# Counting the residual input load and the output-projection adds on one semaphore, and moving the wait that guards reuse of the attention-head buffers

A Trainium2 kernel in raw Bass, reviewed for correctness before it was run.

## The reference

~~~python
import numpy as np
import jax
import jax.numpy as jnp
def _softmax(x, axis=-1):
    return jax.nn.softmax(x, axis=axis)
def _gelu(x):
    return jax.nn.gelu(x, approximate=True)
def _silu(x):
    return jax.nn.silu(x)
def _sigmoid(x):
    return jax.nn.sigmoid(x)
def _layernorm(x, axis=-1, eps=1e-05):
    m = jnp.mean(x, axis=axis, keepdims=True)
    v = jnp.var(x, axis=axis, keepdims=True)
    return (x - m) / jnp.sqrt(v + eps)
def _scatter_add(tgt, idx, src, axis=0):
    return tgt.at[idx].add(src)
def _segment_sum(src, seg, n):
    return jax.ops.segment_sum(src, seg, n)
kernel_name = 'mk_decoder_postln_d1_seqx_r8_07e46f'
def setup_inputs(seed: int=0):
    np.random.seed(seed)
    _w = jnp.asarray
    def _rec_inputs():
        import jax
        import jax.numpy as jnp
        _rk = jax.random.key(seed)
        x = 7.22e-05 + 1 * jax.random.normal(jax.random.fold_in(_rk, 1), (4, 256, 256), jnp.float32)
        _lenS = 256 - jax.random.randint(jax.random.fold_in(_rk, 7), (4,), 0, max(1, 256 // 4) + 1, jnp.int32)
        _lenS2 = 256 - jax.random.randint(jax.random.fold_in(_rk, 8), (4,), 0, max(1, 256 // 4) + 1, jnp.int32)
        _ctx_1024P = jax.random.normal(jax.random.fold_in(_rk, 11), (4, 16, 128), jnp.float32)
        _ctx_1024c = jax.random.dirichlet(jax.random.fold_in(_rk, 511), 0.3 * jnp.ones((16,), jnp.float32), (4, 256))
        _ctx_1024t = jnp.einsum('bsk,bkd->bsd', _ctx_1024c, _ctx_1024P)
        _ctx_1024t = _ctx_1024t * jax.lax.rsqrt(jnp.mean(jnp.square(_ctx_1024t)) + 1e-12) * 0.953939
        ctx_1024 = 2.81802e-05 + 1.00001 * (_ctx_1024t + 0.3 * jax.random.normal(jax.random.fold_in(_rk, 611), (4, 256, 128), jnp.float32))
        return (x, ctx_1024)
    x, ctx_1024 = _rec_inputs()
    def _L0_attn_setup():
        import jax, jax.numpy as jnp
        import numpy as np
        D_MODEL = 256
        N_HEADS = 16
        HEAD_DIM = 128
        WINDOW = 64
        ROPE_BASE = 10000.0
        B, N = (2, 256)
        INNER = N_HEADS * HEAD_DIM
        def _rotate_half(t):
            t1, t2 = jnp.split(t, 2, axis=-1)
            return jnp.concatenate([-t2, t1], axis=-1)
        def _rope(q, k, offset=0):
            D = q.shape[-1]
            inv_freq = 1.0 / ROPE_BASE ** (jnp.arange(0, D, 2, dtype=jnp.float32) / D)
            pos = jnp.arange(q.shape[2], dtype=jnp.float32) + offset
            ang = pos[:, None] * inv_freq[None, :]
            cos = jnp.concatenate([jnp.cos(ang), jnp.cos(ang)], axis=-1)
            sin = jnp.concatenate([jnp.sin(ang), jnp.sin(ang)], axis=-1)
            q_r = q * cos + _rotate_half(q) * sin
            k_r = k * cos + _rotate_half(k) * sin
            return (q_r, k_r)
        key = jax.random.key(seed)
        k1, k2, k3 = jax.random.split(key, 3)
        x = jax.random.normal(k1, (B, N, D_MODEL), dtype=jnp.float32)
        w_qkv = jax.random.normal(k2, (3 * INNER, D_MODEL), dtype=jnp.float32) / np.sqrt(D_MODEL)
        w_o = jax.random.normal(k3, (D_MODEL, INNER), dtype=jnp.float32) / np.sqrt(INNER)
        return {'x': x, 'w_qkv': w_qkv, 'w_o': w_o}
    _L0_attn_all = _L0_attn_setup()
    _L0_attn_in = {k: v for k, v in _L0_attn_all.items() if k in ('w_qkv', 'w_o')}
    del _L0_attn_all
    def _L0_xattn_setup():
        import jax, jax.numpy as jnp
        import numpy as np
        key = jax.random.key(seed)
        ks = jax.random.split(key, 6)
        B, L, N, C, D = (8, 64, 256, 128, 128)
        return {'teacher_logits': jax.random.normal(ks[0], (B, L, N), dtype=jnp.float32), 'teacher_features': jax.random.normal(ks[1], (B, N, C), dtype=jnp.float32), 'Wq': jax.random.normal(ks[2], (D, C), dtype=jnp.float32) * (1.0 / np.sqrt(C)), 'bq': jnp.zeros((D,), dtype=jnp.float32), 'Wk': jax.random.normal(ks[3], (D, C), dtype=jnp.float32) * (1.0 / np.sqrt(C)), 'bk': jnp.zeros((D,), dtype=jnp.float32)}
    _L0_xattn_all = _L0_xattn_setup()
    _L0_xattn_in = {k: v for k, v in _L0_xattn_all.items() if k in ('Wq', 'bq', 'Wk', 'bk')}
    del _L0_xattn_all
    def _L0_ffn_setup():
        import jax, jax.numpy as jnp
        import numpy as np
        LORA_ALPHA = 16.0
        TOP_K = 2
        key = jax.random.key(seed)
        k_x, k_w, k_g, k_a, k_b = jax.random.split(key, 5)
        B, S, H, O, E, R = (2, 256, 256, 256, 8, 16)
        x = jax.random.normal(k_x, (B, S, H), dtype=jnp.float32)
        weight = jax.random.normal(k_w, (O, H), dtype=jnp.float32)
        gate_w = jax.random.normal(k_g, (E, H), dtype=jnp.float32) * 0.02
        A_w = jax.random.normal(k_a, (E, R, H), dtype=jnp.float32) * (1.0 / np.sqrt(H))
        B_w = jax.random.normal(k_b, (E, O, R), dtype=jnp.float32) * 0.01
        return {'x': x, 'weight': weight, 'gate_w': gate_w, 'A_w': A_w, 'B_w': B_w}
    _L0_ffn_all = _L0_ffn_setup()
    _L0_ffn_in = {k: v for k, v in _L0_ffn_all.items() if k in ('weight', 'gate_w', 'A_w', 'B_w')}
    del _L0_ffn_all
    return {'x': x, 'ctx_1024': ctx_1024, 'L0_attn_w_qkv': _L0_attn_in['w_qkv'], 'L0_attn_w_o': _L0_attn_in['w_o'], 'L0_xattn_Wq': _L0_xattn_in['Wq'], 'L0_xattn_bq': _L0_xattn_in['bq'], 'L0_xattn_Wk': _L0_xattn_in['Wk'], 'L0_xattn_bk': _L0_xattn_in['bk'], 'L0_ffn_weight': _L0_ffn_in['weight'], 'L0_ffn_gate_w': _L0_ffn_in['gate_w'], 'L0_ffn_A_w': _L0_ffn_in['A_w'], 'L0_ffn_B_w': _L0_ffn_in['B_w']}
def reference(x, ctx_1024, L0_attn_w_qkv, L0_attn_w_o, L0_xattn_Wq, L0_xattn_bq, L0_xattn_Wk, L0_xattn_bk, L0_ffn_weight, L0_ffn_gate_w, L0_ffn_A_w, L0_ffn_B_w):
    import jax
    import jax.numpy as jnp
    def _L0_attn_ref(x, w_qkv, w_o):
        import jax, jax.numpy as jnp
        import numpy as np
        D_MODEL = 256
        N_HEADS = 16
        HEAD_DIM = 128
        WINDOW = 64
        ROPE_BASE = 10000.0
        B, N = (2, 256)
        INNER = N_HEADS * HEAD_DIM
        def _rotate_half(t):
            t1, t2 = jnp.split(t, 2, axis=-1)
            return jnp.concatenate([-t2, t1], axis=-1)
        def _rope(q, k, offset=0):
            D = q.shape[-1]
            inv_freq = 1.0 / ROPE_BASE ** (jnp.arange(0, D, 2, dtype=jnp.float32) / D)
            pos = jnp.arange(q.shape[2], dtype=jnp.float32) + offset
            ang = pos[:, None] * inv_freq[None, :]
            cos = jnp.concatenate([jnp.cos(ang), jnp.cos(ang)], axis=-1)
            sin = jnp.concatenate([jnp.sin(ang), jnp.sin(ang)], axis=-1)
            q_r = q * cos + _rotate_half(q) * sin
            k_r = k * cos + _rotate_half(k) * sin
            return (q_r, k_r)
        Bq, Nq, _ = x.shape
        qkv = jnp.einsum('bnd,ed->bne', x, w_qkv)
        q, k, v = jnp.split(qkv, 3, axis=-1)
        def to_heads(t):
            return t.reshape(Bq, Nq, N_HEADS, HEAD_DIM).transpose(0, 2, 1, 3)
        q, k, v = (to_heads(q), to_heads(k), to_heads(v))
        q, k = _rope(q, k, offset=0)
        i = jnp.arange(Nq)[:, None]
        j = jnp.arange(Nq)[None, :]
        valid = (j > i - WINDOW) & (j <= i)
        scale = 1.0 / np.sqrt(HEAD_DIM)
        scores = jnp.einsum('bhnd,bhkd->bhnk', q, k) * scale
        scores = jnp.where(valid[None, None], scores, -jnp.inf)
        att = jax.nn.softmax(scores, axis=-1)
        out = jnp.einsum('bhnk,bhkd->bhnd', att, v)
        out = out.transpose(0, 2, 1, 3).reshape(Bq, Nq, INNER)
        y = jnp.einsum('bni,di->bnd', out, w_o)
        return y
    def _L0_xattn_ref(teacher_logits, teacher_features, Wq, bq, Wk, bk):
        import jax, jax.numpy as jnp
        import numpy as np
        query = jnp.einsum('bnc,dc->bnd', teacher_features, Wq) + bq
        key = jnp.einsum('bnc,dc->bnd', teacher_features, Wk) + bk
        energy = jnp.einsum('bnd,bmd->bnm', query, key)
        attention = jax.nn.softmax(energy, axis=-1)
        x_m = jnp.einsum('bln,bmn->blm', teacher_logits, attention)
        return x_m
    def _L0_ffn_ref(x, weight, gate_w, A_w, B_w):
        import jax, jax.numpy as jnp
        import numpy as np
        LORA_ALPHA = 16.0
        TOP_K = 2
        E = gate_w.shape[0]
        out = jnp.einsum('bsh,oh->bso', x, weight)
        logits = jnp.einsum('bsh,eh->bse', x, gate_w)
        probs = jax.nn.softmax(logits, axis=-1)
        topk_w, topk_idx = jax.lax.top_k(probs, TOP_K)
        topk_w = topk_w / jnp.sum(topk_w, axis=-1, keepdims=True)
        onehot = jax.nn.one_hot(topk_idx, E, dtype=x.dtype)
        cw = jnp.einsum('bsk,bske->bse', topk_w, onehot)
        t = jnp.einsum('bsh,erh->bser', x, A_w)
        t = t * cw[..., None]
        lora = jnp.einsum('bser,eor->bso', t, B_w)
        return out + LORA_ALPHA * lora
    x = _layernorm(x + _L0_attn_ref(x, L0_attn_w_qkv, L0_attn_w_o), axis=-1)
    x = _layernorm(x + _L0_xattn_ref(x, ctx_1024, L0_xattn_Wq, L0_xattn_bq, L0_xattn_Wk, L0_xattn_bk), axis=-1)
    x = _layernorm(x + _L0_ffn_ref(x, L0_ffn_weight, L0_ffn_gate_w, L0_ffn_A_w, L0_ffn_B_w), axis=-1)
    return x
_drawn_inputs = setup_inputs
def setup_inputs(seed=0):
    import zlib
    import numpy as np
    out = dict(_drawn_inputs(seed))
    spreads = {'L0_xattn_bq': (0.0, 0.1), 'L0_xattn_bk': (0.0, 0.1)}
    factors = {}
    for name, (base, spread) in spreads.items():
        noise = np.random.default_rng([zlib.crc32(name.encode()), seed]).standard_normal(out[name].shape)
        drawn = base * np.exp(spread * noise) if base else spread * noise
        out[name] = jnp.asarray(drawn.astype(out[name].dtype))
    for name, factor in factors.items():
        out[name] = (out[name] * factor).astype(out[name].dtype)
    return out
~~~

## The kernel before

This version passed the check below.

~~~python
from contextlib import ExitStack
import concourse.bass as bass
from concourse import mybir
F32 = mybir.dt.float32
F32R = mybir.dt.float32r
ALU = mybir.AluOpType
ACT = mybir.ActivationFunctionType
AX = mybir.AxisListType
P = 128
BATCH, SEQ, DM = 4, 256, 256
HEADS, HD, WINDOW = 16, 128, 64
CTX = 128
EXPERTS, RANK = 8, 16
LORA_ALPHA = 16.0
EPS = 1e-5
SCALE = float(HD) ** -0.5
TOK = BATCH * SEQ
KT = DM // P
TILES = TOK // P
GROUPS = HEADS // 2
SLOTS = 4
UNITS = GROUPS * SLOTS
PAIR = 2 * SEQ
S0 = SEQ // 2
S1 = SEQ - WINDOW
SW = S0 + S1
FW = DM + EXPERTS + EXPERTS * RANK
PIECE = 512
QK_H0, QK_H1, WV, WO = range(4)
def build(nc, x_nat, x_T, ctx_T, w_qk, w_v, w_o, xq_T, xk_T, x_bias, ffn_T, lora_bT,
          rope_cos, rope_sin, score_mask, identity, below, out):
    ctx = ExitStack()
    with ctx:
        def sb(name, shape, dt=F32):
            return ctx.enter_context(nc.sbuf_tensor(name, shape, dt))
        def bank(name):
            return ctx.enter_context(nc.psum_tensor(name, [P, 512], F32))
        def sem(name):
            return ctx.enter_context(nc.semaphore(name))
        x_hi = sb("x_hi", [P, KT, TOK], F32R)
        x_lo = sb("x_lo", [P, KT, TOK], F32R)
        acc = sb("acc", [P, TILES, DM])
        stage = sb("stage", [P, 4, PIECE])
        qk_hi = sb("qk_hi", [P, 2, 2, KT, HD], F32R)
        qk_lo = sb("qk_lo", [P, 2, 2, KT, HD], F32R)
        v_hi = sb("v_hi", [P, KT, HEADS * HD], F32R)
        v_lo = sb("v_lo", [P, KT, HEADS * HD], F32R)
        o_hi = sb("o_hi", [P, HEADS * DM], F32R)
        o_lo = sb("o_lo", [P, HEADS * DM], F32R)
        rope = sb("rope", [P, 4, PAIR])
        qr = sb("qr", [P, 2, PAIR])
        kr = sb("kr", [P, 2, PAIR])
        masked = sb("masked", [P, 2, SW])
        probs = sb("probs", [P, 2, S0 + SEQ])
        probs_T = sb("probs_T", [P, 2, SW])
        vals = sb("vals", [P, 2, 2, 2, 2 * HD])
        head_hi = sb("head_hi", [P, SLOTS, PAIR], F32R)
        head_lo = sb("head_lo", [P, SLOTS, PAIR], F32R)
        energy = sb("energy", [P, BATCH, 2, SEQ])
        mix_T = sb("mix_T", [P, BATCH, 2, SEQ])
        cosT = sb("cosT", [P, PAIR])
        sinT = sb("sinT", [P, PAIR])
        mask = sb("mask", [P, SW])
        ident = sb("ident", [P, P])
        xq_w = sb("xq_w", [P, CTX])
        xk_w = sb("xk_w", [P, CTX])
        xbias = sb("xbias", [P, 2])
        ffn_w = sb("ffn_w", [P, KT, FW])
        lora_b = sb("lora_b", [P, DM])
        tri = sb("tri", [P, EXPERTS * EXPERTS])
        nmin = sb("nmin", [P, 2, 2])
        carrier = sb("carrier", [1, 2 * SLOTS])
        rsum = sb("rsum", [P, 2, 2])
        rinv = sb("rinv", [P, 2, 2])
        xmax = sb("xmax", [P, BATCH, 2])
        xsum = sb("xsum", [P, BATCH, 2])
        xinv = sb("xinv", [P, BATCH, 2])
        stats = sb("stats", [P, BATCH, 2, 6])
        moments = sb("moments", [P, 3, BATCH, 2, 2])
        veps = sb("veps", [P, 3, BATCH, 2])
        rstd = sb("rstd", [P, 3, BATCH, 2])
        power = sb("power", [P, 2])
        logit = sb("logit", [P, BATCH, 2, EXPERTS])
        nlmax = sb("nlmax", [P, BATCH, 2])
        lexp = sb("lexp", [P, BATCH, 2, EXPERTS])
        above = sb("above", [P, BATCH, 2, EXPERTS * EXPERTS])
        equal = sb("equal", [P, BATCH, 2, EXPERTS * EXPERTS])
        rank = sb("rank", [P, BATCH, 2 * EXPERTS])
        chosen = sb("chosen", [P, BATCH, 2 * EXPERTS])
        gsum = sb("gsum", [P, BATCH, 2])
        ginv = sb("ginv", [P, BATCH, 2])
        gate = sb("gate", [P, BATCH, 2, EXPERTS])
        x_stage = rope[:, :, :].rearrange("p a n -> p (a n)").rearrange("p (k n) -> p k n", k=KT)
        ctx_sb = kr[:, :, :].rearrange("p a n -> p (a n)")
        flat_vals = vals[:, :, :, :, :].rearrange("p a b c n -> p (a b c n)")
        xq_sb, xk_sb = flat_vals[:, 0:TOK], flat_vals[:, TOK:2 * TOK]
        x1_T = energy
        x2 = rope[:, :, :].rearrange("p b (m n) -> p b m n", m=2)
        x2_T = stage[:, :, :].rearrange("p b (k n) -> p b k n", k=KT)
        lora_t = flat_vals[:, 0:TOK].rearrange("p (b m n) -> p b m n", b=BATCH, m=2)
        lora_tT = flat_vals[:, TOK:2 * TOK].rearrange("p (b n) -> p b n", b=BATCH)
        def final(b):
            return (qr if b < 2 else kr)[:, b % 2, :].rearrange("p (m n) -> p m n", m=2)
        bank_q, bank_k, bank_vy, bank_o = bank("bank_q"), bank("bank_k"), bank("bank_vy"), bank("bank_o")
        bank_s = [bank("bank_s0"), bank("bank_s1")]
        bank_t = [bank("bank_t0"), bank("bank_t1")]
        proj_bank = bank_s + bank_t
        bank_f = [[bank_s[0], bank_s[1]], [bank_o, bank_vy]]
        ctx_in, xT_in, x_in, tab_in, ffn_in = (sem(n) for n in ("ctx_in", "xT_in", "x_in", "tab_in", "ffn_in"))
        piece_in = [sem(f"piece_in{i}") for i in range(4)]
        hi_done = [sem(f"hi_done{i}") for i in range(4)]
        lo_done = [sem(f"lo_done{i}") for i in range(4)]
        xhi_done, x_split = sem("xhi_done"), sem("x_split")
        zeroed = sem("zeroed")
        xproj_ready, xproj_copied = sem("xproj_ready"), sem("xproj_copied")
        energy_ready, xmax_done, xexp_done, xinv_done, energy_done = (
            sem(n) for n in ("energy_ready", "xmax_done", "xexp_done", "xinv_done", "energy_done"))
        mix_ready, mix_copied = sem("mix_ready"), sem("mix_copied")
        q_ready, k_ready, v_ready, v_copied = (sem(n) for n in ("q_ready", "k_ready", "v_ready", "v_copied"))
        q_scaled, k_scaled, q_rotated, k_rotated = (
            sem(n) for n in ("q_scaled", "k_scaled", "q_rotated", "k_rotated"))
        scores_ready, masked_done, exp_done, rinv_done, probs_done = (
            sem(n) for n in ("scores_ready", "masked_done", "exp_done", "rinv_done", "probs_done"))
        t_ready, t_copied, o_ready = sem("t_ready"), sem("t_copied"), sem("o_ready")
        head_hi_done, head_done = sem("head_hi_done"), sem("head_done")
        y_ready, y_added = sem("y_ready"), sem("y_added")
        ln_moments = [sem(f"ln_moments{i}") for i in range(3)]
        ln_stats, ln_veps = sem("ln_stats"), sem("ln_veps")
        ln_rstd = [sem(f"ln_rstd{i}") for i in range(3)]
        x1_done, x1T_ready, x1T_copied = sem("x1_done"), sem("x1T_ready"), sem("x1T_copied")
        xm_ready, x2_summed, x2_done, x2T_ready, x2T_copied = (
            sem(n) for n in ("xm_ready", "x2_summed", "x2_done", "x2T_ready", "x2T_copied"))
        ff_ready, logit_done, lexp_done, gate_step, lora_done = (
            sem(n) for n in ("ff_ready", "logit_done", "lexp_done", "gate_step", "lora_done"))
        lT_ready, lT_copied, f_ready, x3_summed, x3_done = (
            sem(n) for n in ("lT_ready", "lT_copied", "f_ready", "x3_summed", "x3_done"))
        out_done = sem("out_done")
        def back(it, slot, n):
            turns, slot = divmod(slot - n, SLOTS)
            return (it + turns if turns else it), slot
        def present(it, slot, n):
            return not isinstance(it, int) or 0 <= SLOTS * it + slot - n < UNITS
        def first(it):
            return isinstance(it, int) and it == 0
        def wait(eng, semaphore, it, slot, each, plus):
            value = it * (each * SLOTS) + (each * slot + plus)
            if not isinstance(value, int) or value > 0:
                eng.wait_ge(semaphore, value)
        def wait_group(eng, semaphore, it, plus, each=1):
            value = it * each + plus
            if not isinstance(value, int) or value > 0:
                eng.wait_ge(semaphore, value)
        def all_steps(eng, step):
            for slot in range(SLOTS):
                step(0, slot)
            with nc.allow_low_precision("float32r parts are exact"):
                with eng.Fori(1, GROUPS - 1) as it:
                    for slot in range(SLOTS):
                        step(it, slot)
            for slot in range(SLOTS + 4):
                step(GROUPS - 1, slot)
        def staged(piece):
            if piece == WV:
                return stage[:, piece, :].rearrange("p (k n) -> p k n", k=KT)
            return stage[:, piece, :]
        def weight_part(piece, g, part):
            if piece == WV:
                return (v_hi, v_lo)[part][:, :, bass.ds(g * (2 * HD), 2 * HD)]
            if piece == WO:
                return (o_hi, o_lo)[part][:, bass.ds(g * (2 * DM), 2 * DM)]
            return (qk_hi, qk_lo)[part][:, piece, :, :, :].rearrange("p a k n -> p (a k n)")
        block = ctx.enter_context(nc.Block())
        @block.sync
        def _(sp):
            sp.dma_start(ctx_sb, ctx_T).then_inc(ctx_in, 16)
            sp.dma_start(xq_w[:, :], xq_T).then_inc(ctx_in, 16)
            sp.dma_start(xk_w[:, :], xk_T).then_inc(ctx_in, 16)
            sp.dma_start(xbias[:, :], x_bias).then_inc(ctx_in, 16)
            sp.dma_start(x_stage, x_T).then_inc(xT_in, 16)
            def load(piece, g):
                src = (w_qk[g, :, 0:PIECE], w_qk[g, :, PIECE:2 * PIECE], w_v[g, :, :], w_o[g, :, :])[piece]
                sp.dma_start(stage[:, piece, :], src).then_inc(piece_in[piece], 16)
            def reload(piece, g, plus):
                wait_group(sp, lo_done[piece], g, plus)
                load(piece, g + plus)
            load(QK_H0, 0)
            sp.dma_start(cosT[:, :], rope_cos).then_inc(tab_in, 16)
            sp.dma_start(sinT[:, :], rope_sin).then_inc(tab_in, 16)
            load(WV, 0)
            load(QK_H1, 0)
            sp.dma_start(mask[:, :], score_mask).then_inc(tab_in, 16)
            sp.dma_start(ident[:, :], identity).then_inc(tab_in, 16)
            load(WO, 0)
            sp.dma_start(acc[:, :, :], x_nat).then_inc(x_in, 16)
            sp.dma_start(ffn_w[:, :, :], ffn_T).then_inc(ffn_in, 16)
            sp.dma_start(lora_b[:, :], lora_bT).then_inc(ffn_in, 16)
            sp.dma_start(tri[:, :], below).then_inc(ffn_in, 16)
            reload(QK_H0, 0, 1)
            reload(WV, 0, 1)
            with sp.Fori(0, GROUPS - 2) as g:
                for piece, plus in ((QK_H1, 1), (WO, 1), (WV, 2), (QK_H0, 2)):
                    reload(piece, g, plus)
            for piece in (QK_H1, WO):
                reload(piece, GROUPS - 2, 1)
            for b in range(BATCH):
                sp.wait_ge(x3_done, 2 * (b + 1))
                sp.dma_start(out[:, 2 * b:2 * b + 2, :], final(b)).then_inc(out_done, 16)
            sp.wait_ge(out_done, 16 * BATCH)
        @block.tensor
        def _(pe):
            def three_passes(dst, w, x, first, last):
                for n, (a, b) in enumerate(((0, 0), (0, 1), (1, 0))):
                    mm = pe.matmul(dst, w[a], x[b], start=first and n == 0, stop=last and n == 2)
                return mm
            def project(dst, what, slot):
                pair, j = divmod(slot, 2)
                for k in range(KT):
                    mm = three_passes(dst[:, :], (qk_hi[:, j, what, k, :], qk_lo[:, j, what, k, :]),
                                      (x_hi[:, k, pair * PAIR:(pair + 1) * PAIR],
                                       x_lo[:, k, pair * PAIR:(pair + 1) * PAIR]), k == 0, k == KT - 1)
                return mm
            def q_project(it, slot):
                wait_group(pe, lo_done[slot % 2], it, 1)
                wait(pe, q_scaled, it, slot, 1, 0)
                project(bank_q, 0, slot).then_inc(q_ready, 1)
            def k_project(it, slot):
                wait(pe, k_scaled, it, slot, 1, 0)
                project(bank_k, 1, slot).then_inc(k_ready, 1)
            def v_project(it, slot):
                wait_group(pe, lo_done[WV], it, 1)
                wait(pe, y_added, it, slot, 1, -4)
                for m in range(2):
                    tok = slot * SEQ + m * P
                    for k in range(KT):
                        rhs = [v[:, k, bass.ds(it * (2 * HD), 2 * HD)] for v in (v_hi, v_lo)]
                        mm = three_passes(bank_vy[:, m * 2 * HD:(m + 1) * 2 * HD],
                                          (x_hi[:, k, tok:tok + P], x_lo[:, k, tok:tok + P]),
                                          rhs, k == 0, k == KT - 1)
                mm.then_inc(v_ready, 1)
            def scores(it, slot):
                wait(pe, q_rotated, it, slot, 1, 1)
                wait(pe, k_rotated, it, slot, 1, 1)
                q, k = qr[:, slot % 2, :], kr[:, slot % 2, :]
                for b in range(2):
                    wait(pe, masked_done, it, slot, 2, b - 1)
                    o = b * SEQ
                    pe.matmul(bank_s[b][:, 0:S0], q[:, o:o + P], k[:, o:o + P], start=True, stop=True)
                    pe.matmul(bank_s[b][:, S0:SW], q[:, o + P:o + SEQ], k[:, o + WINDOW:o + SEQ],
                              start=True, stop=True).then_inc(scores_ready, 1)
            def transposes(it, slot):
                for b in range(2):
                    wait(pe, probs_done, it, slot, 2, b + 1)
                    wait(pe, t_copied, it, slot, 2, b - 1)
                    t, p = bank_t[b], probs[:, b, :]
                    pe.transpose(t[:, 0:P], p[:, 0:P], ident[:, :])
                    pe.transpose(t[:, P:P + WINDOW], p[0:WINDOW, P:2 * P], ident[0:WINDOW, 0:WINDOW])
                    pe.transpose(t[:, P + WINDOW:SW], p[:, 2 * P:3 * P], ident[:, :]).then_inc(t_ready, 1)
            def attend(it, slot):
                pair, j = divmod(slot, 2)
                wait(pe, head_done, it, slot, 1, 0)
                for b in range(2):
                    wait(pe, v_copied, it, 2 * pair, 1, b + 1)
                    wait(pe, t_copied, it, slot, 2, b + 1)
                    o = b * SEQ
                    v = vals[:, pair, b, :, j * HD:(j + 1) * HD]
                    pe.matmul(bank_o[:, o:o + P + WINDOW], v[:, 0, :], probs_T[:, b, 0:P + WINDOW],
                              start=True, stop=False, skip_group_check=True)
                    pe.matmul(bank_o[:, o + P:o + SEQ], v[:, 1, :], probs_T[:, b, P + WINDOW:SW],
                              start=False, stop=True, skip_group_check=True).then_inc(o_ready, 1)
            def out_project(it, slot):
                pair, b = divmod(slot, 2)
                wait_group(pe, lo_done[WO], it, 1)
                wait(pe, head_done, it, 2 * pair, 1, 2)
                if present(it, slot, -4):
                    wait(pe, v_copied, *back(it, slot, -4), 1, 1)
                else:
                    wait(pe, y_added, it, slot, 1, 0)
                for m in range(2):
                    c = b * SEQ + m * P
                    for j in range(2):
                        rhs = [w[:, bass.ds(it * (2 * DM) + j * DM, DM)] for w in (o_hi, o_lo)]
                        mm = three_passes(bank_vy[:, m * DM:(m + 1) * DM],
                                          (head_hi[:, 2 * pair + j, c:c + P], head_lo[:, 2 * pair + j, c:c + P]),
                                          rhs, j == 0, j == 1)
                mm.then_inc(y_ready, 1)
            def step(it, slot):
                if present(it, slot, 0):
                    q_project(it, slot)
                if present(it, slot, 2):
                    transposes(*back(it, slot, 2))
                if present(it, slot, 0):
                    k_project(it, slot)
                if present(it, slot, 2):
                    attend(*back(it, slot, 2))
                if first(it) and slot == 0:
                    cross_energy()
                if first(it) and slot == 1:
                    cross_transposes()
                    pe.wait_ge(mix_copied, BATCH)
                if present(it, slot, 1):
                    scores(*back(it, slot, 1))
                if present(it, slot, 0):
                    v_project(it, slot)
                if present(it, slot, 4):
                    out_project(*back(it, slot, 4))
            def cross_project():
                pe.wait_ge(ctx_in, 64)
                for n in range(4):
                    w, o = (xq_w, xk_w)[n // 2], (n % 2) * PAIR
                    pe.matmul(proj_bank[n][:, :], w[:, :], ctx_sb[:, o:o + PAIR],
                              start=True, stop=True).then_inc(xproj_ready, 1)
            def cross_energy():
                pe.wait_ge(xproj_copied, 4)
                for b in range(BATCH):
                    for m in range(2):
                        o = b * SEQ
                        mm = pe.matmul(proj_bank[b][:, m * SEQ:(m + 1) * SEQ],
                                       xq_sb[:, o + m * P:o + (m + 1) * P], xk_sb[:, o:o + SEQ],
                                       start=True, stop=True)
                    mm.then_inc(energy_ready, 1)
            def cross_transposes():
                for b in range(BATCH):
                    pe.wait_ge(energy_done, b + 1)
                    for k in range(2):
                        for m in range(2):
                            c = k * SEQ + m * P
                            mm = pe.transpose(proj_bank[b][:, c:c + P], energy[:, b, m, k * P:(k + 1) * P],
                                              ident[:, :])
                    mm.then_inc(mix_ready, 1)
            cross_project()
            pe.wait_ge(x_split, 2)
            pe.wait_ge(tab_in, 64)
            all_steps(pe, step)
            def x1_transposes(b):
                pe.wait_ge(x1_done, 2 * (b + 1))
                if b:
                    pe.wait_ge(x1T_copied, b)
                for k in range(KT):
                    for m in range(2):
                        mm = pe.transpose(bank_q[:, k * SEQ + m * P:k * SEQ + (m + 1) * P],
                                          acc[:, 2 * b + m, k * P:(k + 1) * P], ident[:, :])
                mm.then_inc(x1T_ready, 1)
            def cross_mix(b):
                pe.wait_ge(x1T_copied, b + 1)
                if b:
                    pe.wait_ge(x2_summed, b)
                for m in range(2):
                    for k in range(KT):
                        mm = pe.matmul(bank_k[:, m * SEQ:(m + 1) * SEQ], x1_T[:, b, k, m * P:(m + 1) * P],
                                       mix_T[:, b, k, :], start=(k == 0), stop=(k == KT - 1))
                mm.then_inc(xm_ready, 1)
            def x2_transposes(b):
                pe.wait_ge(x2_done, 2 * (b + 1))
                if b:
                    pe.wait_ge(x2T_copied, b)
                for k in range(KT):
                    for m in range(2):
                        mm = pe.transpose(bank_t[0][:, k * SEQ + m * P:k * SEQ + (m + 1) * P],
                                          x2[:, b, m, k * P:(k + 1) * P], ident[:, :])
                mm.then_inc(x2T_ready, 1)
            def feed_forward(b):
                pe.wait_ge(x2T_copied, b + 1)
                if b == 0:
                    pe.wait_ge(ffn_in, 48)
                if b == 1:
                    pe.wait_ge(y_added, UNITS)
                if b >= 2:
                    pe.wait_ge(x3_summed, 2 * (b - 1))
                for m in range(2):
                    for k in range(KT):
                        mm = pe.matmul(bank_f[b % 2][m][:, 0:FW], x2_T[:, b, k, m * P:(m + 1) * P],
                                       ffn_w[:, k, :], start=(k == 0), stop=(k == KT - 1),
                                       skip_group_check=True)
                mm.then_inc(ff_ready, 1)
            def lora_transposes(b):
                pe.wait_ge(lora_done, 2 * (b + 1))
                if b:
                    pe.wait_ge(lT_copied, b)
                for m in range(2):
                    mm = pe.transpose(bank_t[1][:, m * P:(m + 1) * P], lora_t[:, b, m, :], ident[:, :])
                mm.then_inc(lT_ready, 1)
            def lora_add(b):
                pe.wait_ge(lT_copied, b + 1)
                for m in range(2):
                    mm = pe.matmul(bank_f[b % 2][m][:, 0:DM], lora_tT[:, b, m * P:(m + 1) * P],
                                   lora_b[:, :], start=False, stop=True, skip_group_check=True)
                mm.then_inc(f_ready, 1)
            stages = (x1_transposes, cross_mix, x2_transposes, feed_forward, lora_transposes, lora_add)
            for t in range(BATCH + len(stages) - 1):
                for n in reversed(range(len(stages))):
                    if 0 <= t - n < BATCH:
                        stages[n](t - n)
        @block.vector
        def _(dve):
            def q_scale(it, slot):
                rotate(it, slot, q_ready, q_rotated, bank_q, 0).then_inc(q_scaled, 1)
            def k_scale(it, slot):
                rotate(it, slot, k_ready, k_rotated, bank_k, 2).then_inc(k_scaled, 1)
            def rotate(it, slot, ready, rotated, src, n):
                wait(dve, ready, it, slot, 1, 1)
                wait(dve, rotated, it, slot, 1, 0)
                h = HD // 2
                dve.tensor_tensor(rope[:, n, :], src[:, :], cosT[:, :], ALU.mult)
                dve.tensor_tensor(rope[0:h, n + 1, :], src[h:HD, :], sinT[h:HD, :], ALU.mult)
                return dve.tensor_tensor(rope[h:HD, n + 1, :], src[0:h, :], sinT[0:h, :], ALU.mult)
            def mask_and_max(it, slot):
                for b in range(2):
                    wait(dve, scores_ready, it, slot, 2, b + 1)
                    wait(dve, exp_done, it, slot, 2, b - 1)
                    dve.memset(carrier[0:1, 2 * slot + b:2 * slot + b + 1], 0.0)
                    for t, (a, z) in enumerate(((0, S0), (S0, SW))):
                        last = dve.tensor_tensor_reduce(masked[:, b, a:z], bank_s[b][:, a:z], mask[:, a:z],
                                                        -SCALE, 3e38, ALU.add, ALU.min, nmin[:, b, t:t + 1])
                    last.then_inc(masked_done, 1)
            def normalise(it, slot):
                for b in range(2):
                    wait(dve, exp_done, it, slot, 2, b + 1)
                    dve.reciprocal(rinv[:, b, :], rsum[:, b, :]).then_inc(rinv_done, 1)
                    wait(dve, rinv_done, it, slot, 2, b + 1)
                    dve.tensor_scalar(probs[:, b, 0:S0], probs[:, b, 0:S0], rinv[:, b, 0:1], None, ALU.mult)
                    dve.tensor_scalar(probs[:, b, P + WINDOW:], probs[:, b, P + WINDOW:], rinv[:, b, 1:2],
                                      None, ALU.mult).then_inc(probs_done, 1)
            def head_low(it, slot):
                wait(dve, head_hi_done, it, slot, 1, 1)
                dve.tensor_tensor(head_lo[:, slot, :], bank_o[:, :], head_hi[:, slot, :].bitcast(F32),
                                  ALU.subtract).then_inc(head_done, 1)
            def add_output(it, slot):
                wait(dve, y_ready, it, slot, 1, 1)
                wait(dve, y_added, it, slot, 1, 0)
                rows = acc[:, 2 * slot:2 * slot + 2, :].rearrange("p m n -> p (m n)")
                dve.tensor_tensor(rows, bank_vy[:, :], rows, ALU.add).then_inc(y_added, 1)
            def cross_max(b):
                dve.wait_ge(energy_ready, b + 1)
                dve.tensor_reduce(xmax[:, b, :], proj_bank[b][:, :].rearrange("p (m n) -> p m n", m=2),
                                  AX.X, ALU.max, negate=True).then_inc(xmax_done, 1)
            def cross_normalise(b):
                dve.wait_ge(xexp_done, b + 1)
                dve.reciprocal(xinv[:, b, :], xsum[:, b, :]).then_inc(xinv_done, 1)
                dve.wait_ge(xinv_done, b + 1)
                for m in range(2):
                    last = dve.tensor_scalar(energy[:, b, m, :], energy[:, b, m, :], xinv[:, b, m:m + 1],
                                             None, ALU.mult)
                last.then_inc(energy_done, 1)
            def step(it, slot):
                if present(it, slot, 0):
                    q_scale(it, slot)
                    k_scale(it, slot)
                if first(it) and slot == 0:
                    for b in range(BATCH):
                        cross_max(b)
                    for b in range(BATCH):
                        cross_normalise(b)
                if first(it) and slot == 3:
                    dve.wait_ge(x_in, 16)
                if present(it, slot, 2):
                    head_low(*back(it, slot, 2))
                if present(it, slot, 1):
                    mask_and_max(*back(it, slot, 1))
                    normalise(*back(it, slot, 1))
                if present(it, slot, 4):
                    add_output(*back(it, slot, 4))
            for b in range(2):
                dve.memset(probs[:, b, P:P + WINDOW], 0.0).then_inc(zeroed, 1)
            dve.memset(power[:, :], -0.5).then_inc(zeroed, 1)
            dve.wait_ge(xT_in, 16)
            for c in range(2):
                part = slice(c * PAIR, (c + 1) * PAIR)
                dve.tensor_copy(x_hi[:, :, part], x_stage[:, :, part]).then_inc(xhi_done, 1)
            for c in range(2):
                part = slice(c * PAIR, (c + 1) * PAIR)
                dve.wait_ge(xhi_done, c + 1)
                dve.tensor_tensor(x_lo[:, :, part], x_stage[:, :, part], x_hi[:, :, part].bitcast(F32),
                                  ALU.subtract).then_inc(x_split, 1)
            dve.wait_ge(x_split, 2)
            dve.wait_ge(tab_in, 64)
            all_steps(dve, step)
            self_count = [0]
            def norm_stats(n, b, tiles):
                for m in range(2):
                    dve.bn_stats(stats[:, b, m, :], tiles[:, m, :]).then_inc(ln_stats, 1)
                    self_count[0] += 1
                dve.wait_ge(ln_stats, self_count[0])
                for m in range(2):
                    last = dve.bn_aggr(moments[:, n, b, m, :], stats[:, b, m, :])
                last.then_inc(ln_moments[n], 1)
            def norm_apply(n, b, tiles, done):
                dve.wait_ge(ln_rstd[n], b + 1)
                for m in range(2):
                    dve.tensor_scalar(tiles[:, m, :], tiles[:, m, :], moments[:, n, b, m, 0:1],
                                      rstd[:, n, b, m:m + 1], ALU.subtract, ALU.mult).then_inc(done, 1)
            def ln1(b):
                tiles = acc[:, 2 * b:2 * b + 2, :]
                dve.wait_ge(y_added, UNITS - BATCH + b + 1)
                norm_stats(0, b, tiles)
                norm_apply(0, b, tiles, x1_done)
            def ln2(b):
                dve.wait_ge(xm_ready, b + 1)
                dve.wait_ge(x1_done, 2 * (b + 1))
                dve.tensor_tensor(x2[:, b, :, :], bank_k[:, :].rearrange("p (m n) -> p m n", m=2),
                                  acc[:, 2 * b:2 * b + 2, :], ALU.add).then_inc(x2_summed, 1)
                dve.wait_ge(x2_summed, b + 1)
                norm_stats(1, b, x2[:, b, :, :])
                norm_apply(1, b, x2[:, b, :, :], x2_done)
            gates = [0]
            def own(instruction):
                gates[0] += 1
                instruction.then_inc(gate_step, 1)
                dve.wait_ge(gate_step, gates[0])
            def gating(b):
                f, e8 = bank_f[b % 2], EXPERTS
                dve.wait_ge(ff_ready, b + 1)
                for m in range(2):
                    dve.tensor_copy(logit[:, b, m, :], f[m][:, DM:DM + e8]).then_inc(logit_done, 1)
                dve.wait_ge(logit_done, 4 * b + 2)
                dve.tensor_reduce(nlmax[:, b, :], logit[:, b, :, :], AX.X, ALU.max,
                                  negate=True).then_inc(logit_done, 2)
                other = logit[:, b, :, :].unsqueeze(2).to_broadcast([P, 2, e8, e8])
                mine = logit[:, b, :, :].unsqueeze(3).to_broadcast([P, 2, e8, e8])
                gt = above[:, b, :, :].rearrange("p m (e f) -> p m e f", f=e8)
                eq = equal[:, b, :, :].rearrange("p m (e f) -> p m e f", f=e8)
                dve.tensor_tensor(eq, other, mine, ALU.is_equal)
                own(dve.tensor_tensor(gt, other, mine, ALU.is_gt))
                own(dve.tensor_tensor(equal[:, b, :, :], equal[:, b, :, :],
                                      tri[:, :].unsqueeze(1).to_broadcast([P, 2, e8 * e8]), ALU.mult))
                own(dve.tensor_tensor(above[:, b, :, :], above[:, b, :, :], equal[:, b, :, :], ALU.add))
                own(dve.tensor_reduce(rank[:, b, :], above[:, b, :, :].rearrange("p m (e f) -> p (m e) f", f=e8),
                                      AX.X, ALU.add))
                dve.wait_ge(lexp_done, b + 1)
                own(dve.scalar_tensor_tensor(chosen[:, b, :], rank[:, b, :], 1.5,
                                             lexp[:, b, :, :].rearrange("p m e -> p (m e)"), ALU.is_lt, ALU.mult))
                picked = chosen[:, b, :].rearrange("p (m e) -> p m e", m=2)
                own(dve.tensor_reduce(gsum[:, b, :], picked, AX.X, ALU.add))
                own(dve.reciprocal(ginv[:, b, :], gsum[:, b, :]))
                own(dve.scalar_tensor_tensor(gate[:, b, :, :], picked, LORA_ALPHA,
                                             ginv[:, b, :].unsqueeze(2).to_broadcast([P, 2, e8]),
                                             ALU.mult, ALU.mult))
                for m in range(2):
                    dve.tensor_tensor(lora_t[:, b, m, :].rearrange("p (e r) -> p e r", e=e8),
                                      f[m][:, DM + e8:FW].rearrange("p (e r) -> p e r", e=e8),
                                      gate[:, b, m, :].unsqueeze(2).to_broadcast([P, e8, RANK]),
                                      ALU.mult).then_inc(lora_done, 1)
            def ln3(b):
                dve.wait_ge(f_ready, b + 1)
                dve.wait_ge(x2_done, 2 * (b + 1))
                for m in range(2):
                    dve.tensor_tensor(final(b)[:, m, :], bank_f[b % 2][m][:, 0:DM], x2[:, b, m, :],
                                      ALU.add).then_inc(x3_summed, 1)
                dve.wait_ge(x3_summed, 2 * (b + 1))
                norm_stats(2, b, final(b))
                norm_apply(2, b, final(b), x3_done)
            for t in range(BATCH + 5):
                for stage_of, behind in ((ln1, 0), (ln3, 5), (gating, 3), (ln2, 1)):
                    if 0 <= t - behind < BATCH:
                        stage_of(t - behind)
        @block.scalar
        def _(act):
            def weight_high(piece, g, reuse=None):
                wait_group(act, piece_in[piece], g, 16, 16)
                if reuse is not None:
                    wait_group(act, k_ready, g, reuse, SLOTS)
                act.activation(weight_part(piece, g, 0), staged(piece), ACT.Copy).then_inc(hi_done[piece], 1)
            def copy_probs(it, slot):
                for b in range(2):
                    wait(act, t_ready, it, slot, 2, b + 1)
                    wait(act, o_ready, it, slot, 2, b - 1)
                    act.activation(probs_T[:, b, :], bank_t[b][:, 0:SW], ACT.Copy).then_inc(t_copied, 1)
            def head_high(it, slot):
                wait(act, o_ready, it, slot, 2, 2)
                wait(act, y_ready, it, 2 * (slot // 2), 1, -2)
                act.activation(head_hi[:, slot, :], bank_o[:, :], ACT.Copy).then_inc(head_hi_done, 1)
            def exps(it, slot):
                for b in range(2):
                    wait(act, masked_done, it, slot, 2, b + 1)
                    wait(act, t_ready, it, slot, 2, b - 1)
                    act.activation(probs[:, b, 0:S0], masked[:, b, 0:S0], ACT.Exp, bias=nmin[:, b, 0:1],
                                   scale=-1.0, accum_out=rsum[:, b, 0:1])
                    act.activation(probs[:, b, P + WINDOW:], masked[:, b, S0:SW], ACT.Exp, bias=nmin[:, b, 1:2],
                                   scale=-1.0, accum_out=rsum[:, b, 1:2]).then_inc(exp_done, 1)
            def copy_values(it, slot):
                pair, b = divmod(slot, 2)
                wait(act, v_ready, it, slot, 1, 1)
                wait(act, o_ready, it, 2 * pair, 2, -4)
                act.activation(vals[:, pair, b, :, :].rearrange("p m n -> p (m n)"), bank_vy[:, :],
                               ACT.Copy).then_inc(v_copied, 1)
            def step(it, slot):
                if present(it, slot, 2):
                    copy_probs(*back(it, slot, 2))
                if slot < SLOTS:
                    if slot == 0:
                        weight_high(QK_H1, it, 0)
                    if slot == 1:
                        weight_high(WO, it)
                    if slot == 2 and present(it, slot, -4):
                        weight_high(WV, it + 1)
                    if slot == 3 and present(it, slot, -4):
                        weight_high(QK_H0, it + 1, -1)
                if present(it, slot, 2):
                    head_high(*back(it, slot, 2))
                if first(it) and slot == 0:
                    cross_exps()
                if first(it) and slot == 1:
                    copy_mix()
                if present(it, slot, 1):
                    exps(*back(it, slot, 1))
                if present(it, slot, 0):
                    copy_values(it, slot)
            def cross_exps():
                for b in range(BATCH):
                    act.wait_ge(xmax_done, b + 1)
                    for m in range(2):
                        last = act.activation(energy[:, b, m, :], proj_bank[b][:, m * SEQ:(m + 1) * SEQ], ACT.Exp,
                                              bias=xmax[:, b, m:m + 1], accum_out=xsum[:, b, m:m + 1])
                    last.then_inc(xexp_done, 1)
            def copy_mix():
                for b in range(BATCH):
                    act.wait_ge(mix_ready, b + 1)
                    act.activation(mix_T[:, b, :, :].rearrange("p k n -> p (k n)"), proj_bank[b][:, :],
                                   ACT.Copy).then_inc(mix_copied, 1)
            for n in range(4):
                act.wait_ge(xproj_ready, n + 1)
                dst, o = (xq_sb, xk_sb)[n // 2], (n % 2) * PAIR
                act.activation(dst[:, o:o + PAIR], proj_bank[n][:, :], ACT.Identity,
                               bias=xbias[:, n // 2:n // 2 + 1]).then_inc(xproj_copied, 1)
            weight_high(QK_H0, 0)
            weight_high(WV, 0)
            act.wait_ge(zeroed, 3)
            all_steps(act, step)
            def copy_x1T(b):
                act.wait_ge(x1T_ready, b + 1)
                act.activation(x1_T[:, b, :, :].rearrange("p k n -> p (k n)"), bank_q[:, :],
                               ACT.Copy).then_inc(x1T_copied, 1)
            def copy_x2T(b):
                act.wait_ge(x2T_ready, b + 1)
                act.activation(x2_T[:, b, :, :].rearrange("p k n -> p (k n)"), bank_t[0][:, :],
                               ACT.Copy).then_inc(x2T_copied, 1)
            def gate_exps(b):
                act.wait_ge(logit_done, 4 * b + 4)
                for m in range(2):
                    last = act.activation(lexp[:, b, m, :], logit[:, b, m, :], ACT.Exp, bias=nlmax[:, b, m:m + 1])
                last.then_inc(lexp_done, 1)
            def copy_loraT(b):
                act.wait_ge(lT_ready, b + 1)
                act.activation(lora_tT[:, b, :], bank_t[1][:, 0:SEQ], ACT.Copy).then_inc(lT_copied, 1)
            for t in range(BATCH + 4):
                for stage_of, behind in ((copy_loraT, 4), (gate_exps, 3), (copy_x2T, 2), (copy_x1T, 0)):
                    if 0 <= t - behind < BATCH:
                        stage_of(t - behind)
        @block.gpsimd
        def _(pool):
            def weight_low(piece, g):
                wait_group(pool, hi_done[piece], g, 1)
                pool.tensor_tensor(weight_part(piece, g, 1), staged(piece), weight_part(piece, g, 0).bitcast(F32),
                                   ALU.subtract).then_inc(lo_done[piece], 1)
            def rotate(it, slot, scaled, n, dst, rotated):
                wait(pool, scaled, it, slot, 1, 1)
                wait(pool, scores_ready, it, slot, 2, -2)
                pool.tensor_tensor(dst[:, slot % 2, :], rope[:, n, :], rope[:, n + 1, :],
                                   ALU.add).then_inc(rotated, 1)
            def step(it, slot):
                if present(it, slot, 0):
                    rotate(it, slot, q_scaled, 0, qr, q_rotated)
                    rotate(it, slot, k_scaled, 2, kr, k_rotated)
                if slot < SLOTS:
                    if slot == 0:
                        weight_low(QK_H1, it)
                    if slot == 1:
                        weight_low(WO, it)
                    if slot == 2 and present(it, slot, -4):
                        weight_low(WV, it + 1)
                    if slot == 3 and present(it, slot, -4):
                        weight_low(QK_H0, it + 1)
            weight_low(QK_H0, 0)
            weight_low(WV, 0)
            all_steps(pool, step)
            count = 0
            def inverse_std(n, b):
                nonlocal count
                pool.wait_ge(ln_moments[n], b + 1)
                pool.tensor_scalar(veps[:, n, b, :], moments[:, n, b, :, 1], EPS, None, ALU.add).then_inc(ln_veps, 1)
                count += 1
                pool.wait_ge(ln_veps, count)
                pool.tensor_tensor(rstd[:, n, b, :], veps[:, n, b, :], power[:, :], ALU.pow).then_inc(ln_rstd[n], 1)
            pool.wait_ge(zeroed, 3)
            for t in range(BATCH + 5):
                for n, behind in ((0, 0), (2, 5), (1, 1)):
                    if 0 <= t - behind < BATCH:
                        inverse_std(n, t - behind)
def kernel(**inputs):
    import numpy as np
    import concourse.bacc as bacc
    from concourse.bass_utils import run_bass_kernel_spmd
    f32 = np.float32
    a = {k: np.asarray(v) for k, v in inputs.items()}
    x = a["x"].reshape(TOK, DM)
    wqkv, inner = a["L0_attn_w_qkv"], HEADS * HD
    qk = wqkv[:2 * inner].reshape(2, GROUPS, 2, HD, KT, P)
    v = wqkv[2 * inner:].reshape(GROUPS, 2 * HD, KT, P)
    o = a["L0_attn_w_o"].reshape(DM, GROUPS, 2, HD)
    lay = {
        "x_nat": x.reshape(TILES, P, DM).transpose(1, 0, 2),
        "x_T": x.reshape(TOK, KT, P).transpose(2, 1, 0),
        "ctx_T": a["ctx_1024"].reshape(TOK, CTX).T,
        "w_qk": qk.transpose(1, 5, 2, 0, 4, 3).reshape(GROUPS, P, 2 * PIECE),
        "w_v": v.transpose(0, 3, 2, 1).reshape(GROUPS, P, PIECE),
        "w_o": o.transpose(1, 3, 2, 0).reshape(GROUPS, P, PIECE),
        "xq_T": a["L0_xattn_Wq"].T,
        "xk_T": a["L0_xattn_Wk"].T,
        "x_bias": np.stack([a["L0_xattn_bq"], a["L0_xattn_bk"]], axis=1),
        "ffn_T": np.concatenate([a["L0_ffn_weight"], a["L0_ffn_gate_w"],
                                 a["L0_ffn_A_w"].reshape(EXPERTS * RANK, DM)], axis=0)
                   .reshape(FW, KT, P).transpose(2, 1, 0),
        "lora_bT": a["L0_ffn_B_w"].transpose(0, 2, 1).reshape(EXPERTS * RANK, DM),
    }
    half = HD // 2
    inv_freq = (f32(1.0) / f32(10000.0) ** (np.arange(0, HD, 2, dtype=f32) / f32(HD))).astype(f32)
    angle = inv_freq[:, None] * np.arange(SEQ, dtype=f32)[None, :]
    cos, sin = np.cos(angle).astype(f32), np.sin(angle).astype(f32)
    query = np.arange(P)[:, None]
    key0, key1 = np.arange(S0)[None, :], np.arange(WINDOW, SEQ)[None, :]
    seen = np.concatenate([(key0 <= query) & (key0 > query - WINDOW),
                           (key1 <= query + P) & (key1 > query + P - WINDOW)], axis=1)
    expert = np.arange(EXPERTS)
    lay |= {
        "rope_cos": np.tile(np.concatenate([cos, cos]), (1, 2)),
        "rope_sin": np.tile(np.concatenate([sin, -sin]), (1, 2)),
        "score_mask": np.where(seen, f32(0), f32(-1e30)),
        "identity": np.eye(P, dtype=f32),
        "below": np.tile((expert[None, :] < expert[:, None]).astype(f32).reshape(1, -1), (P, 1)),
    }
    nc = bacc.Bacc("TRN2", target_bir_lowering=False, num_devices=1)
    arrays, args = {}, []
    for name, value in lay.items():
        arrays[name + "_dram"] = np.ascontiguousarray(value)
        args.append(nc.dram_tensor(name + "_dram", value.shape, F32, kind="ExternalInput").ap())
    args.append(nc.dram_tensor("out_dram", (P, TILES, DM), F32, kind="ExternalOutput").ap())
    build(nc, *args)
    r = run_bass_kernel_spmd(nc, [arrays], core_ids=[0])
    got = r.results[0]["out_dram"]
    return np.ascontiguousarray(got.transpose(1, 0, 2)).reshape(BATCH, SEQ, DM)
~~~

## The change

The load of `x_nat` into `acc` loses its own semaphore and instead raises `y_added` by `LOADED` = 16, so one counter describes the state of the residual accumulator: loaded, then added to 32 times. Every wait on `y_added` moves up by 16, and the vector engine's separate wait for the load goes away because the first `add_output` now waits for 16 itself. `head_high` takes its permission to overwrite a head slot from `y_added` instead of `y_ready`, so the same counter also guards that reuse.

~~~diff
--- before.py
+++ after.py
@@ -26,8 +26,9 @@
 SW = S0 + S1
 FW = DM + EXPERTS + EXPERTS * RANK
 PIECE = 512
 QK_H0, QK_H1, WV, WO = range(4)
+LOADED = 16
 def build(nc, x_nat, x_T, ctx_T, w_qk, w_v, w_o, xq_T, xk_T, x_bias, ffn_T, lora_bT,
           rope_cos, rope_sin, score_mask, identity, below, out):
     ctx = ExitStack()
     with ctx:
@@ -105,9 +106,9 @@
         bank_s = [bank("bank_s0"), bank("bank_s1")]
         bank_t = [bank("bank_t0"), bank("bank_t1")]
         proj_bank = bank_s + bank_t
         bank_f = [[bank_s[0], bank_s[1]], [bank_o, bank_vy]]
-        ctx_in, xT_in, x_in, tab_in, ffn_in = (sem(n) for n in ("ctx_in", "xT_in", "x_in", "tab_in", "ffn_in"))
+        ctx_in, xT_in, tab_in, ffn_in = (sem(n) for n in ("ctx_in", "xT_in", "tab_in", "ffn_in"))
         piece_in = [sem(f"piece_in{i}") for i in range(4)]
         hi_done = [sem(f"hi_done{i}") for i in range(4)]
         lo_done = [sem(f"lo_done{i}") for i in range(4)]
         xhi_done, x_split = sem("xhi_done"), sem("x_split")
@@ -190,9 +191,9 @@
             load(QK_H1, 0)
             sp.dma_start(mask[:, :], score_mask).then_inc(tab_in, 16)
             sp.dma_start(ident[:, :], identity).then_inc(tab_in, 16)
             load(WO, 0)
-            sp.dma_start(acc[:, :, :], x_nat).then_inc(x_in, 16)
+            sp.dma_start(acc[:, :, :], x_nat).then_inc(y_added, LOADED)
             sp.dma_start(ffn_w[:, :, :], ffn_T).then_inc(ffn_in, 16)
             sp.dma_start(lora_b[:, :], lora_bT).then_inc(ffn_in, 16)
             sp.dma_start(tri[:, :], below).then_inc(ffn_in, 16)
             reload(QK_H0, 0, 1)
@@ -227,9 +228,9 @@
                 wait(pe, k_scaled, it, slot, 1, 0)
                 project(bank_k, 1, slot).then_inc(k_ready, 1)
             def v_project(it, slot):
                 wait_group(pe, lo_done[WV], it, 1)
-                wait(pe, y_added, it, slot, 1, -4)
+                wait(pe, y_added, it, slot, 1, LOADED - 4)
                 for m in range(2):
                     tok = slot * SEQ + m * P
                     for k in range(KT):
                         rhs = [v[:, k, bass.ds(it * (2 * HD), 2 * HD)] for v in (v_hi, v_lo)]
@@ -273,9 +274,9 @@
                 wait(pe, head_done, it, 2 * pair, 1, 2)
                 if present(it, slot, -4):
                     wait(pe, v_copied, *back(it, slot, -4), 1, 1)
                 else:
-                    wait(pe, y_added, it, slot, 1, 0)
+                    wait(pe, y_added, it, slot, 1, LOADED)
                 for m in range(2):
                     c = b * SEQ + m * P
                     for j in range(2):
                         rhs = [w[:, bass.ds(it * (2 * DM) + j * DM, DM)] for w in (o_hi, o_lo)]
@@ -362,9 +363,9 @@
                 pe.wait_ge(x2T_copied, b + 1)
                 if b == 0:
                     pe.wait_ge(ffn_in, 48)
                 if b == 1:
-                    pe.wait_ge(y_added, UNITS)
+                    pe.wait_ge(y_added, LOADED + UNITS)
                 if b >= 2:
                     pe.wait_ge(x3_summed, 2 * (b - 1))
                 for m in range(2):
                     for k in range(KT):
@@ -425,9 +426,9 @@
                 dve.tensor_tensor(head_lo[:, slot, :], bank_o[:, :], head_hi[:, slot, :].bitcast(F32),
                                   ALU.subtract).then_inc(head_done, 1)
             def add_output(it, slot):
                 wait(dve, y_ready, it, slot, 1, 1)
-                wait(dve, y_added, it, slot, 1, 0)
+                wait(dve, y_added, it, slot, 1, LOADED)
                 rows = acc[:, 2 * slot:2 * slot + 2, :].rearrange("p m n -> p (m n)")
                 dve.tensor_tensor(rows, bank_vy[:, :], rows, ALU.add).then_inc(y_added, 1)
             def cross_max(b):
                 dve.wait_ge(energy_ready, b + 1)
@@ -449,10 +450,8 @@
                     for b in range(BATCH):
                         cross_max(b)
                     for b in range(BATCH):
                         cross_normalise(b)
-                if first(it) and slot == 3:
-                    dve.wait_ge(x_in, 16)
                 if present(it, slot, 2):
                     head_low(*back(it, slot, 2))
                 if present(it, slot, 1):
                     mask_and_max(*back(it, slot, 1))
@@ -489,9 +488,9 @@
                     dve.tensor_scalar(tiles[:, m, :], tiles[:, m, :], moments[:, n, b, m, 0:1],
                                       rstd[:, n, b, m:m + 1], ALU.subtract, ALU.mult).then_inc(done, 1)
             def ln1(b):
                 tiles = acc[:, 2 * b:2 * b + 2, :]
-                dve.wait_ge(y_added, UNITS - BATCH + b + 1)
+                dve.wait_ge(y_added, LOADED + UNITS - BATCH + b + 1)
                 norm_stats(0, b, tiles)
                 norm_apply(0, b, tiles, x1_done)
             def ln2(b):
                 dve.wait_ge(xm_ready, b + 1)
@@ -565,9 +564,9 @@
                     wait(act, o_ready, it, slot, 2, b - 1)
                     act.activation(probs_T[:, b, :], bank_t[b][:, 0:SW], ACT.Copy).then_inc(t_copied, 1)
             def head_high(it, slot):
                 wait(act, o_ready, it, slot, 2, 2)
-                wait(act, y_ready, it, 2 * (slot // 2), 1, -2)
+                wait(act, y_added, it, 2 * (slot // 2), 1, LOADED - 2)
                 act.activation(head_hi[:, slot, :], bank_o[:, :], ACT.Copy).then_inc(head_hi_done, 1)
             def exps(it, slot):
                 for b in range(2):
                     wait(act, masked_done, it, slot, 2, b + 1)
~~~

## The check

The check is the build for the chip, then a run in the instruction-level simulator with its race detector on. The run must end, and the outputs must be finite and agree with the reference within bounds. The ways it can end:

A. it passes
B. a data race: two accesses to the same memory (SBUF, PSUM or DRAM) that nothing orders, a PSUM bank conflict among them
C. a semaphore race: a wait that different increments can meet, or an increment or clear that is not ordered with a wait and can change what the wait sees
D. deadlock or hang: instructions wait on each other for ever, whether the build finds the cycle, the simulator stops, or the run times out
E. NaN or inf turns up in an output or on the way
F. wrong values: finite, but they differ from the reference by more than the check allows
G. a read of memory that was never written or still holds another tile's data, or an access out of bounds
H. the build refuses the kernel: no space, an operand or instruction that the hardware rules do not allow, or a check of the builder such as low-precision accumulation
I. the chip stops the program with an error

## The review, before the run

**Increments of `y_added`.** There are two sources: one DMA (`then_inc(y_added, LOADED)`) and 32 `add_output` calls of +1, for a final value of 48. The first add, unit 0, executes `wait(dve, y_added, it, slot, 1, LOADED)`, which is 16. Only the DMA can reach 16, so the load precedes every add. Add u waits for 16+u, so values 17 to 48 each belong to one known add. No wait of 17 or more can be met by a different mix of increments.

**`acc`.** The DMA writes it first. `add_output` reads and writes it after value 16, which replaces the removed `x_in` wait. `ln1(b)` waits for 16+32-4+b+1, that is 45 to 48, which is the add of unit 28+b. Later readers go through `x1_done`. All are ordered.

**Waits below 16.** `wait` skips only values ≤ 0, so waits that used to vanish in group 0 are now issued. `v_project` of units 0 to 3 waits for 12, 13, 14 and 15, and `head_high` of units 0 and 1 waits for 14. These can pass on a partial DMA count. The Trainium skill's DMA page says that an intermediate count does not tell which bytes have landed, and that DMA waits should be multiples of 16. Neither instruction touches `acc`, and neither has an earlier out-projection to wait for, so nothing relies on those values. A detector that rejects a partial DMA wait or a counter shared by DMA and engine is the remaining risk. This is the place that deserves the least trust.

**Can the load be late for ever?** On the sync queue nothing before `sp.dma_start(acc...)` waits; the first `reload` comes after it. `acc` aliases nothing. The new early waits on PE and ACT therefore always end.

**`bank_vy`.** `v_project(u)` needs adds 0..u-5, because `out_project(u-5)` used the bank last. The wait is 16+u-4, exactly u-4 adds. The tail of `out_project` waits for 16+u, so adds 0..u-1 are done. `feed_forward(1)` waits for 48. All are correctly shifted.

**`head_hi` reuse.** `head_high` of group g, pair p waits for 14+4g+2p, which is 4g+2p-2 adds. That covers both out-projections of the same pair in the previous group. Each add follows `y_ready`, so the chain PE read → `y_ready` → DVE add → `y_added` → ACT write holds, and the new wait is stronger than the old one. `head_lo` follows through `head_hi_done`.

**Deadlock from the stronger wait.** ACT runs `head_high(u)` in step u+2. For an even slot it needs adds up to u-3, which DVE performs at the end of step u+1. Unit 4 waits for 18, so adds 0 and 1; add 1 is in DVE step 5 and `head_high(4)` in ACT step 6. Unit 6 waits for 20, so add 3 in DVE step 7 against ACT step 8.

DVE step u+1 needs PE step u+1 and ACT step u+1 (`exps`, `head_high(u-1)`). `out_project(u-3)` needs `v_copied` of unit u+1, also in ACT step u+1. Nothing there needs ACT step u+2. Had the wait asked for add u-2, `head_low(u)` would block that add in the same DVE step; it does not. For odd slots there is one more step of slack.

The drain keeps the margin: `head_high(30)` needs add 27 from DVE step 31 and runs in ACT step 32.

**Loops.** `back` gives `(it-1, slot)` for a lag of 4, so at `it`=1 `add_output` waits for 16 to 19. The peeled first and last groups use the same formula.

**The rest.** No use of `x_in` remains, and the tuple has four names for four semaphores. Shapes, dtypes, PSUM flags and numerics are untouched. No read loses its initialisation.

Chances: A 0.77, B 0.03, C 0.12, D 0.03, E 0.005, F 0.01, G 0.005, H 0.025, I 0.005.

Forecast: A

## The result

The version failed with a semaphore race.

~~~text
SemaphoreRace: PE (I-156) waits for semaphore $147 y_added >= 12, which can be met part-way through SP (I-65) (incremented it to 16): on hardware the wait may pass before all of it has landed.
~~~

## The repair

A later version passed the same check. Against the failing version:

~~~diff
--- before.py
+++ after.py
@@ -229,7 +229,8 @@
                 project(bank_k, 1, slot).then_inc(k_ready, 1)
             def v_project(it, slot):
                 wait_group(pe, lo_done[WV], it, 1)
-                wait(pe, y_added, it, slot, 1, LOADED - 4)
+                if not first(it):
+                    wait(pe, y_added, it, slot, 1, LOADED - 4)
                 for m in range(2):
                     tok = slot * SEQ + m * P
                     for k in range(KT):
@@ -565,7 +566,8 @@
                     act.activation(probs_T[:, b, :], bank_t[b][:, 0:SW], ACT.Copy).then_inc(t_copied, 1)
             def head_high(it, slot):
                 wait(act, o_ready, it, slot, 2, 2)
-                wait(act, y_added, it, 2 * (slot // 2), 1, LOADED - 2)
+                if not first(it):
+                    wait(act, y_added, it, 2 * (slot // 2), 1, LOADED - 2)
                 act.activation(head_hi[:, slot, :], bank_o[:, :], ACT.Copy).then_inc(head_hi_done, 1)
             def exps(it, slot):
                 for b in range(2):
~~~

## Which parts matter

Each of these was run through the same check:

- only the part of the repair at lines 232 to 232 (from `wait(pe, y_added, it, slot, 1, LOADED - 4)`) of the failing version: passed the check
- only the part of the repair at lines 568 to 568 (from `wait(act, y_added, it, 2 * (slot // 2), 1, LOADED - 2)`) of the failing version: failed with a semaphore race, as before

## Why

**The lines.** The load of `acc` now raises the counter that the adds use: `sp.dma_start(acc[:, :, :], x_nat).then_inc(y_added, LOADED)`, with `LOADED` = 16. The wait in `v_project` became `wait(pe, y_added, it, slot, 1, LOADED - 4)`.

The helper `wait` computes `it * (each * SLOTS) + (each * slot + plus)` and drops a wait only when the value is known and not above 0.

**The arithmetic.** Before the change, `plus` was -4, so units 0 to 3 gave -4, -3, -2 and -1, and no wait was issued. With `plus` = 12 the same four units give 12, 13, 14 and 15. The base of the counter moved to 16, but the test that drops needless waits still compares with 0.

The first add waits for 16, so below 16 only the DMA can raise the counter. A DMA's 16 arrives in parts, as its engines finish one by one, so a wait for 12 can pass in the middle of it. The message says this: PE waits for `y_added >= 12`, "which can be met part-way through SP (I-65) (incremented it to 16)". Only `v_project` in group 0, slot 0 produces 12; `head_high` never asks for less than 14. PE (I-156) is therefore the wait of unit 0.

**The repair.** `if not first(it):` in `v_project` removes the waits for 12 to 15. From group 1 the values are 16 and up: unit 4 waits for 16, the complete load, and unit 5 for 17, the load plus one add. The run with this part alone passed, so it is the part that decides.

It is a cure rather than a mask. The removed waits ordered nothing: no out-projection has used `bank_vy` before units 0 to 3, and `v_project` does not read `acc`. The version before the change issued no wait there either.

**The other part.** The same guard in `head_high` removes the waits for 14 of units 0 and 1; units 2 and 3 reach `head_high` inside the loop, where `it` is not a Python int, so `first(it)` is false and their wait for 16 stays. Alone it left the failure in place, and the check passes without it. In group 0 no earlier out-projection has read the head slots, so it removes only waits with nothing to guard. The moved counts in `out_project`, `add_output`, `ln1` and `feed_forward` stand unchanged in the passing version.

**What is not settled.** The wait for 14 in `head_high` is also a partial count of the same DMA, yet the run that kept it passed. In the code, no complete wait on `y_added` reaches ACT before that point; the first waits for 16, in `v_project` of unit 4, `head_high` of unit 2 and `add_output` of unit 0, all stand two steps later. The load may simply have landed by then in the simulation, or the detector may apply a narrower rule. The runs do not say which. The message names only 12; whether 13, 14 and 15 on PE would each be reported alone was not run.

## On a chip

Probably no harm to results: the wait could pass early on a chip, since the Trainium skill's DMA page says an intermediate count does not tell which bytes have landed, but by the code neither `v_project` nor `head_high` in group 0 reads `acc` or overwrites what an out-projection has written or read. Every engine access to `acc` follows a wait of 16 or more, which cannot be met before the load is complete. This rests on that page and the code; no run on a chip is shown.

## The review in hindsight

The review named the cause and chose another letter. Under "Waits below 16" it counted 12, 13, 14 and 15 for `v_project`, said they "can pass on a partial DMA count", and called this the place that deserves the least trust. It then put C at 0.12 and forecast A.

What went wrong is the weight given to "Neither instruction touches `acc`, and neither has an earlier out-projection to wait for, so nothing relies on those values." That is true as an account of the data, but it answers whether harm follows. The check runs a race detector, and case C speaks of increments and waits, not of what the wait protects; the message reports a wait that part of one increment can meet. The review named a detector that rejects a partial DMA wait as the remaining risk, but gave it a low chance without evidence that the detector judges by consequence.

The code gave a sign. In the version that passed, every wait on a DMA semaphore was a multiple of 16: `ctx_in` 64, `xT_in` 16, `x_in` 16, `tab_in` 64, `ffn_in` 48, `out_done` 64, `piece_in` in steps of 16. The change introduced the only waits for less than a DMA's full 16, through a helper that still tests `value > 0`.

Its findings on `acc`, `bank_vy` and the absence of deadlock are consistent with the repaired version, which keeps those counts and passes.

## What to carry to other kernels

When a DMA and engine instructions raise the same semaphore, evaluate every wait on it over the first trips and look for values strictly inside the DMA's 16. When a counter's base moves, check the helper that drops needless waits: a test against 0 no longer drops what it used to. Treat a wait that can be met part-way through a DMA's increment as a fault in itself under a race detector, even if the instruction behind it reads none of the loaded bytes.
